# A change to a kernel

A Trainium2 kernel in raw Bass. Each change is traced through the code before it is run; then its result is given, and at the end why.

## The inputs

From the reference program:

~~~python
kernel_name = 'mk_perceiver_d1_seqx_r4_9c0083'
~~~

The reference program's inputs, by name, type and shape:

~~~text
x: float32 [2, 256, 256]
ctx_1024: float32 [2, 4096, 256]
L0_xattn_w_q: float32 [256, 1024]
L0_xattn_w_k: float32 [256, 1024]
L0_xattn_w_v: float32 [256, 1024]
L0_xattn_w_o: float32 [1024, 256]
L0_attn_Wq: float32 [256, 1024]
L0_attn_Wkv: float32 [256, 2048]
L0_attn_Wo: float32 [1024, 256]
L0_attn_pre_proj: float32 [16, 16]
L0_attn_post_proj: float32 [16, 16]
L0_attn_mem_k: float32 [16, 16, 64]
L0_attn_mem_v: float32 [16, 16, 64]
L0_ffn_w_gate: float32 [768, 256]
L0_ffn_w_up: float32 [768, 256]
L0_ffn_w_down: float32 [256, 768]
~~~

## The kernel

This version passes the check below. Parts that the changes do not touch are left out, as marked.

~~~python
from contextlib import ExitStack
import concourse.bass as bass
from concourse import mybir
F32 = mybir.dt.float32
F32R = mybir.dt.float32r
ALU = mybir.AluOpType
ACT = mybir.ActivationFunctionType
X = mybir.AxisListType.X
P = 128
BATCH, SEQ, D = 2, 256, 256
CTX = 4096
HEADS, DH = 16, 64
INNER = HEADS * DH
TOK_TILES = BATCH * SEQ // P
QT = SEQ // P
DC = D // P
PAIRS = HEADS // 2
# ... lines 18 to 28 left out
def wait_past(eng, sem, value):
    if not isinstance(value, int) or value > 0:
        eng.wait_ge(sem, value)
# ... lines 32 to 52 left out
def cross_attention(nc, x, ctx_in, w_q, w_k, w_v, w_o, x_res, ident):
    CHUNK = 512
    STEPS = CTX // CHUNK
    KT = CHUNK // P
    LOAD = 4
    LOADS = CTX // P // LOAD
# ... lines 59 to 61 left out
    A, B = 0, 1
    with ExitStack() as stack:
        r = Resources(nc, stack)
        ctx_rows = r.sbuf("ctx_rows", [P, LOAD, D])
        ctxT_hi = r.sbuf("ctxT_hi", [P, DC, CTX], F32R)
        ctxT_lo = r.sbuf("ctxT_lo", [P, DC, CTX], F32R)
        k_split = r.sbuf("k_split", [P, 2, CTX], F32R)
        k_ones = r.sbuf("k_ones", [P, 2, CTX], F32R)
        v_near = r.sbuf("v_near", [P, HALF, PAIR])
        v_far = r.sbuf("v_far", [P, 2, HALF, PAIR])
        q_twice = r.sbuf("q_twice", [P, 2, SEQ], F32R)
        q_low_max = r.sbuf("q_low_max", [P, 2, SEQ], F32R)
        probs = r.sbuf("probs", [P, 2, 2, KT * SEQ])
        more_rows = [probs[:, n, h, :].rearrange("p (t d) -> p t d", t=LOAD) for n in range(2) for h in range(2)]
        prob_sum = r.sbuf("prob_sum", [P, 2, KT * SEQ])
        xn = prob_sum[:, 0, :].rearrange("p (t d) -> p t d", t=TOK_TILES)
        xnT = r.sbuf("xnT", [P, DC, BATCH * SEQ])
        stats = r.sbuf("stats", [P, TOK_TILES, 6])
        moments = r.sbuf("moments", [P, TOK_TILES, 2])
        power = r.sbuf("power", [P, TOK_TILES])
        w_raw = r.sbuf("w_raw", [P, DC, 4 * PAIR])
        w_hi = r.sbuf("w_hi", [P, DC, 3 * PAIR], F32R)
        w_lo = r.sbuf("w_lo", [P, DC, 3 * PAIR], F32R)
        wq_pair = r.sbuf("wq_pair", [P, DC, 2 * DH])
        wo_pair = r.sbuf("wo_pair", [P, D])
# ... lines 87 to 93 stand in the diff
        score_banks = r.psum("score_banks", [P, 4, CHUNK])
        scores = [score_banks[:, 0:2, :], score_banks[:, 2:4, :]]
        k_ps = [r.psum("k_ps0", [P, CHUNK]), r.psum("k_ps1", [P, CHUNK])]
        v_ps = r.psum("v_ps", [P, CHUNK])
        out_ps = r.psum("out_ps", [P, CHUNK])
        flat_scores = [s[:, :, :].rearrange("p a b -> p (a b)") for s in scores]
        x_loaded = r.sem("x_loaded")
        SLOTS = 1 + len(more_rows)
        ctx_loaded = [r.sem(f"ctx_loaded{slot}") for slot in range(SLOTS)]
        w_loaded = r.sem("w_loaded")
        wo_loaded = r.sem("wo_loaded")
        ones_a = r.sem("ones_a")
        consts_ready = r.sem("consts_ready")
        norm_chain = r.sem("norm_chain")
        inverse_std = r.sem("inverse_std")
        xT_made = r.sem("xT_made")
        xT_copied = r.sem("xT_copied")
        ctxT_made = r.sem("ctxT_made")
        ctx_high = r.sem("ctx_high")
        ctx_low = r.sem("ctx_low")
        w_high = r.sem("w_high")
        w_low = r.sem("w_low")
        wq_copied = r.sem("wq_copied")
# ... lines 117 to 121 left out
        k_staged = r.sem("k_staged")
# ... lines 123 to 126 left out
        pre_made = r.sem("pre_made")
        max_done = r.sem("max_done")
# ... lines 129 to 133 left out
        sum_done = r.sem("sum_done")
        fold_done = r.sem("fold_done")
        pv_done = r.sem("pv_done")
        den_made = r.sem("den_made")
        recip_done = r.sem("recip_done")
        outT_ready = r.sem("outT_ready")
        y_made = r.sem("y_made")
        y_added = r.sem("y_added")
        def v_before(b, i):
            return b * (PAIRS + 1) * STEPS + (0 if is_first(i) else (i + 1) * STEPS)
        def v_pieces(b, i, parity, j):
            for_next = not (isinstance(i, int) and i == PAIRS - 1)
            if is_first(i):
                return [(2 * j, parity, for_next), (2 * j + 1, 1 - parity, False)]
            return [(j, parity, for_next)]
        def v_bank(m):
            return (out_ps, v_ps)[m % 2]
        def slot_of(n):
            slots = [m % SLOTS if m < LOADS else 0 for m in range(n + 1)]
            return slots[n], slots[:n].count(slots[n])
        def rows_of(n):
            slot = slot_of(n)[0]
# ... lines 156 to 168 stand in the diff
            act.wait_ge(ctxT_made, n + 1)
            for c, bank in enumerate(context_banks(n)):
                act.activation(ctxT_hi[:, c, n % LOADS * CHUNK:(n % LOADS + 1) * CHUNK], bank, ACT.Copy
                               ).then_inc(ctx_high, 1)
        def context_low(dve, n):
            keys = slice(n % LOADS * CHUNK, (n % LOADS + 1) * CHUNK)
            for c, bank in enumerate(context_banks(n)):
                dve.wait_ge(ctx_high, DC * n + c + 1)
                dve.tensor_tensor(ctxT_lo[:, c, keys], bank, ctxT_hi[:, c, keys].bitcast(F32), ALU.subtract
                                  ).then_inc(ctx_low, 1)
        def next_group(b, i, j):
            last_pair = isinstance(i, int) and i == PAIRS - 1 and b < BATCH - 1
            return (b + 1) * LOADS + j - 1 if last_pair and j > 0 else None
        def is_first(it):
            return isinstance(it, int) and it == 0
        def last_batch(b, i):
            return b - 1 if is_first(i) else b
        x_tiles = x.rearrange("b (t p) d -> p (b t) d", p=P)
        ctx_tiles = ctx_in.rearrange("b (p t) d -> b p t d", p=P)
        block = stack.enter_context(nc.Block())
        @block.sync
        def _(sp):
            def load_weights(i):
                widths = (PAIR, PAIR, PAIR if isinstance(i, int) and i == PAIRS - 1 else 2 * PAIR)
                for n, (w, width) in enumerate(zip((w_q, w_k, w_v), widths)):
                    sp.dma_start(w_raw[:, :, n * PAIR:n * PAIR + width],
                                 w[:, bass.ds(i * PAIR, width)].rearrange("(c p) n -> p c n", p=P)
                                 ).then_inc(w_loaded, 16)
            sp.dma_start(x_res[:, :, :], x_tiles).then_inc(x_loaded, 16)
            for b in range(BATCH):
                for n in range(b * LOADS, (b + 1) * LOADS):
                    slot, before = slot_of(n)
                    if before > 0:
                        sp.wait_ge(ctxT_made, load_before(n) + 1)
                    tiles = slice(n % LOADS * LOAD, (n % LOADS + 1) * LOAD)
                    sp.dma_start(rows_of(n), ctx_tiles[b, :, tiles, :]).then_inc(ctx_loaded[slot], 16)
                    if n == SLOTS - 1:
                        load_weights(0)
                def body(it, b, i, parity):
                    wait_past(sp, w_low, it)
                    wait_past(sp, wq_copied, it)
                    if not is_first(it):
                        load_weights(i)
                    wait_past(sp, y_made, it)
                    sp.dma_start(wo_pair[:, :], w_o[bass.ds(i * P, P), :]).then_inc(wo_loaded, 16)
                    wait_past(sp, scores_made, 2 * STEPS * it)
                    if is_first(it):
                        sp.wait_ge(consts_ready, 5)
                        sp.wait_ge(ones_a, 1)
                    for j in range(1, STEPS, 2):
                        keys = slice((j - 1) * CHUNK, (j + 1) * CHUNK)
# ... lines 220 to 226 stand in the diff
            pool.memset(ones[:, :], 1.0).then_inc(consts_ready, 1)
            pool.wait_ge(consts_ready, 2)
            pool.memset(k_ones[DH:P, A, :].bitcast(F32), 0.0).then_inc(consts_ready, 1)
            pool.wait_ge(consts_ready, 3)
            invert_std(pool, moments, power, norm_chain, inverse_std)
            pool.wait_ge(inverse_std, 3)
            pool.memset(k_ones[0:DH, B, :].bitcast(F32), 0.0).then_inc(consts_ready, 1)
            pool.wait_ge(consts_ready, 4)
            pool.memset(k_ones[0:1, B, :].bitcast(F32), 1.0).then_inc(consts_ready, 1)
            def body(it, b, i, parity):
                pool.wait_ge(w_high, it + 1)
                pool.tensor_tensor(w_lo[:, :, :], w_raw[:, :, PAIR:], w_hi[:, :, :].bitcast(F32),
                                   ALU.subtract).then_inc(w_low, 1)
                pool.wait_ge(w_low, it + 1)
                for j in range(STEPS):
                    keys = slice(j * CHUNK, (j + 1) * CHUNK)
                    pool.wait_ge(k_staged, STEPS * it + j + 1)
                    pool.wait_ge(k_high, 2 * (STEPS * it + j) + 2)
                    pool.tensor_tensor(k_split[DH:P, A, keys], keys_staged[j % 2][0:DH], k_split[0:DH, A, keys].bitcast(F32),
                                       ALU.subtract).then_inc(k_low[A], 1)
                    pool.tensor_tensor(k_split[0:DH, B, keys], keys_staged[j % 2][DH:P], k_split[DH:P, B, keys].bitcast(F32),
                                       ALU.subtract).then_inc(k_low[B], 1)
                for h in (A, B):
# ... lines 250 to 256 stand in the diff
            act.activation(k_ones[DH:DH + 1, A, :], ones[DH:DH + 1, 0:1].to_broadcast([1, CTX]), ACT.Copy
                           ).then_inc(ones_a, 1)
            def split_weights(it, b, i):
                act.wait_ge(w_loaded, 48 * it + 48)
                wait_past(act, v_made, v_before(b, i))
                act.activation(w_hi[:, :, :], w_raw[:, :, PAIR:], ACT.Copy).then_inc(w_high, 1)
                act.activation(wq_pair[:, :, :], w_raw[:, :, 0:PAIR], ACT.Copy).then_inc(wq_copied, 1)
            def copy_v(b, i, parity, j):
                for m, half, for_next in v_pieces(b, i, parity, j):
                    act.wait_ge(v_made, v_before(b, i) + m + 1)
                    src = v_bank(m)[:, :].rearrange("p (t d) -> p t d", t=V_TILES)
                    tiles = slice(j * V_TILES, (j + 1) * V_TILES)
                    if for_next:
                        act.activation(v_far[:, parity, tiles, :], src[:, :, PAIR:2 * PAIR], ACT.Copy)
# ... lines 271 to 278 stand in the diff
                        act.activation(q_twice[half:half + DH, h, :], v_ps[h * DH:(h + 1) * DH, 0:SEQ],
                                       ACT.Copy).then_inc(q_high, 1)
                for j in range(STEPS + 1):
                    if j < STEPS:
                        keys = slice(j * CHUNK, (j + 1) * CHUNK)
                        act.wait_ge(k_made, STEPS * it + j + 1)
                        ps = k_ps[j % 2]
                        act.activation(k_split[0:DH, A, keys], ps[0:DH, :], ACT.Copy).then_inc(k_high, 1)
                        act.activation(k_split[DH:P, B, keys], ps[DH:P, :], ACT.Copy).then_inc(k_high, 1)
# ... lines 288 to 297 stand in the diff
                    for h in (A, B):
                        n = 2 * (STEPS * it + j) + h
                        act.wait_ge(scores_made, n + 1)
                        if j >= 2 or not is_first(it):
                            act.wait_ge(sum_done, n - 3)
                            act.wait_ge(pv_done, STEPS * it + j - 1)
                        act.activation(probs[:, j % 2, h, :], flat_scores[h], ACT.Exp, scale=SCALE
# ... lines 305 to 310 stand in the diff
                    context_high(act, next_group(b, i, STEPS))
            for b in range(BATCH):
                if b == 0:
                    for n in range(LOADS):
                        context_high(act, n)
# ... lines 316 to 322 stand in the diff
            normalise_rows(dve, x_res, xn, stats, moments, norm_chain, inverse_std)
            def divide(before):
                dve.wait_ge(den_made, before + 1)
                dve.reciprocal(recip, out_ps[:, 0:SEQ]).then_inc(recip_done, 1)
                dve.wait_ge(recip_done, before + 1)
                wait_past(dve, y_made, before)
                dve.tensor_tensor(outT[:, :], out_ps[:, SEQ:2 * SEQ], recip, ALU.mult).then_inc(outT_ready, 1)
            def add_output(before, b):
                dve.wait_ge(y_made, before + 1)
                dst = x_res[:, b * QT:(b + 1) * QT, :]
                dve.tensor_tensor(dst, dst, out_ps[:, :].rearrange("p (t d) -> p t d", t=QT), ALU.add
                                  ).then_inc(y_added, 1)
            def body(it, b, i, parity):
                def low_queries():
                    dve.wait_ge(q_high, 4 * it + 4)
                    dve.tensor_tensor(q_low_max[0:DH, A, :], v_ps[0:DH, 0:SEQ], q_twice[0:DH, A, :].bitcast(F32),
# ... lines 339 to 356 stand in the diff
                dve.tensor_scalar(neg_max[:, :, 0:P:DH], row_max[:, :, :], -1.0, None, ALU.mult
                                  ).then_inc(max_chain, 1)
                dve.wait_ge(maxT_made, it + 1)
                dve.tensor_copy(q_low_max[0:DH, B, :], k_ps[0][0:DH, 0:SEQ]).then_inc(max_ready, 1)
                for j in range(STEPS):
                    for h in (A, B):
                        n = 2 * (STEPS * it + j) + h
                        dve.wait_ge(exp_done, n + 1)
                        if j == 0:
                            dve.tensor_copy(prob_sum[:, h, :], probs[:, 0, h, :]).then_inc(sum_done, 1)
                        else:
                            dve.wait_ge(sum_done, n - 1)
                            dve.tensor_tensor(prob_sum[:, h, :], prob_sum[:, h, :], probs[:, j % 2, h, :], ALU.add
                                              ).then_inc(sum_done, 1)
                    if next_group(b, i, j) is not None:
                        context_low(dve, next_group(b, i, j))
                dve.wait_ge(sum_done, 2 * STEPS * (it + 1))
                half = KT * SEQ // 2
                dve.tensor_tensor(prob_sum[:, :, 0:half], prob_sum[:, :, 0:half], prob_sum[:, :, half:2 * half],
                                  ALU.add).then_inc(fold_done, 1)
                dve.wait_ge(fold_done, 2 * it + 1)
                dve.tensor_tensor(prob_sum[:, :, 0:SEQ], prob_sum[:, :, 0:SEQ], prob_sum[:, :, SEQ:2 * SEQ],
                                  ALU.add).then_inc(fold_done, 1)
                if next_group(b, i, STEPS) is not None:
                    context_low(dve, next_group(b, i, STEPS))
            for b in range(BATCH):
                for n in range(LOADS if b == 0 else 0):
                    context_low(dve, n)
                    if n == 3:
# ... lines 386 to 392 stand in the diff
        def _(pe):
            mm = pe.matmul
            def transpose_context(n):
                slot, before = slot_of(n)
                pe.wait_ge(ctx_loaded[slot], 16 * (before + 1))
                if n >= LOADS:
                    pe.wait_ge(ctx_low, DC * n)
                elif n >= 2:
                    pe.wait_ge(ctx_low, DC * (n - 1))
                for t in range(LOAD):
                    for c in range(DC):
                        last = pe.transpose(context_banks(n)[c][:, t * P:(t + 1) * P],
                                            rows_of(n)[:, t, c * P:(c + 1) * P], ident[:, :])
                last.then_inc(ctxT_made, 1)
            def transpose_x():
                pe.wait_ge(norm_chain, NORMALISED)
                for c in range(DC):
                    for t in range(TOK_TILES):
                        last = pe.transpose(k_ps[c][:, t * P:(t + 1) * P], xn[:, t, c * P:(c + 1) * P], ident[:, :])
                    last.then_inc(xT_made, 1)
            def project_q(it, b):
                pe.wait_ge(wq_copied, it + 1)
                for c in range(DC):
                    last = mm(v_ps[:, 0:SEQ], wq_pair[:, c, :], xnT[:, c, b * SEQ:(b + 1) * SEQ],
                              start=(c == 0), stop=(c == DC - 1))
                last.then_inc(q_made, 1)
            def passes_of():
                return [(w, s, c) for w, s in ((w_hi, ctxT_lo), (w_lo, ctxT_hi), (w_hi, ctxT_hi)) for c in range(DC)]
            def project_k(it, j):
                passes = passes_of()
                for n, (w, s, c) in enumerate(passes):
                    last = mm(k_ps[j % 2][:, :], w[:, c, 0:PAIR], s[:, c, j * CHUNK:(j + 1) * CHUNK],
                              start=(n == 0), stop=(n == len(passes) - 1))
                last.then_inc(k_made, 1)
            def project_v(it, b, i, parity, j, tiles=None):
                passes = passes_of()
                pieces = v_pieces(b, i, parity, j)
                todo = [(piece, t) for piece in pieces for t in range(V_TILES)]
                if tiles is not None:
                    todo = todo[len(todo) // 2:] if tiles else todo[:len(todo) // 2]
                for (m, half, for_next), t in todo:
                    if t == 0 and m == 0:
                        wait_past(pe, y_added, it)
                    elif t == 0 and m == 1:
                        pe.wait_ge(q_low, 2 * it + 2)
                    elif t == 0:
                        pe.wait_ge(v_copied, v_before(b, i) + m - 1)
                    width = 2 * PAIR if for_next else PAIR
                    tile = half * HALF + j * V_TILES + t
                    for n, (w, s, c) in enumerate(passes):
                        last = mm(v_bank(m)[:, t * 2 * PAIR:t * 2 * PAIR + width], s[:, c, tile * P:(tile + 1) * P],
                                  w[:, c, PAIR:PAIR + width], start=(n == 0), stop=(n == len(passes) - 1))
                    if t == V_TILES - 1:
                        last.then_inc(v_made, 1)
            def scores_for_max(it, j):
                keys = slice(j * CHUNK, (j + 1) * CHUNK)
                pe.wait_ge(k_high, 2 * (STEPS * it + j) + 2)
                for qt in range(QT):
                    if j > 0:
                        pe.wait_ge(max_done, QT * (STEPS * it + j - 1) + qt + 1)
                    elif qt == 0:
                        wait_past(pe, exp_done, 2 * STEPS * it)
                    for h in (A, B):
                        rows = slice(h * DH, (h + 1) * DH)
                        last = mm(score_banks[:, 2 * qt + 1 - h, :], q_twice[rows, h, qt * P:(qt + 1) * P],
                                  k_split[rows, h, keys], start=True, stop=True)
                    last.then_inc(pre_made, 1)
# ... lines 460 to 470 left out
            def product_with_v(it, b, i, parity, j):
                if j == 0:
                    pe.wait_ge(v_copied, v_before(b, i) + len(v_pieces(b, i, parity, 0)) * STEPS)
                pe.wait_ge(exp_done, 2 * (STEPS * it + j) + 2)
                for t in range(KT):
                    half, tile = (j * KT + t) // HALF, (j * KT + t) % HALF
                    v = v_near[:, tile, :] if half == parity else v_far[:, 1 - parity, tile, :]
                    for h in (A, B):
                        last = mm(out_ps[h * DH:(h + 1) * DH, SEQ:2 * SEQ], v[:, h * DH:(h + 1) * DH],
                                  probs[:, j % 2, h, t * SEQ:(t + 1) * SEQ],
                                  start=(j == 0 and t == 0), stop=(j == STEPS - 1 and t == KT - 1))
                last.then_inc(pv_done, 1)
            def sum_over_keys(it):
                pe.wait_ge(fold_done, 2 * it + 2)
                for h in (A, B):
                    last = mm(out_ps[h * DH:(h + 1) * DH, 0:SEQ], ones[:, :], prob_sum[:, h, 0:SEQ],
                              start=True, stop=True)
                last.then_inc(den_made, 1)
            def project_output(it):
                pe.wait_ge(outT_ready, it + 1)
                pe.wait_ge(wo_loaded, 16 * (it + 1))
                for qt in range(QT):
# ... lines 493 to 520 stand in the diff
                last.then_inc(maxT_made, 1)
                project_v(it, b, i, parity, STEPS - 1, tiles=0)
                pe.wait_ge(q_low, 2 * it + 2)
                pe.wait_ge(max_ready, 2 * it + 2)
                for h in (A, B):
                    pe.wait_ge(k_copied[h], 8 * STEPS * (it + 1))
                for j in range(STEPS):
                    for h in (A, B):
                        scores_by_keys(it, j, h)
                    if j == 0:
                        project_v(it, b, i, parity, STEPS - 1, tiles=1)
                    if j > 0:
# ... lines 533 to 538 stand in the diff
            for b in range(BATCH):
                for n in range(LOADS if b == 0 else 0):
                    transpose_context(n)
                    if n == 2:
                        transpose_x()
                if b == 0:
# ... lines 545 to 551 stand in the diff
KEYS = MEM + SEQ
ROWS = P // HEADS
GPS = 2
STEP_ROWS = GPS * ROWS
SA_STEPS = SEQ // STEP_ROWS
RING = 3
LOW = -3.0e38
FF = 768
FC = FF // P
BLOCK = 32
NB = FF * D // P // BLOCK
W_MAX = 2.0 ** 3 - 1.0
ROUND = 1.5 * 2.0 ** 23
TINY = 1e-12
WT_BANKS = FF * D // P // 512
GATE, UP, DOWN = range(3)
W_OPS = 9
W_PARTS = 6
def load_ffn_weight(sp, dst, w, loaded):
    sp.dma_start(dst.rearrange("p (t i) -> p t i", t=w.shape[0] // P),
                 w.rearrange("(t p) i -> p t i", p=P)).then_inc(loaded, 16)
def quantise_weight(dve, part, w, scales, chain, done):
# ... lines 574 to 576 left out
    if part == 0:
        dve.tensor_reduce(top, w, X, ALU.max).then_inc(chain, 1)
    elif part == 1:
        dve.tensor_reduce(bottom, w, X, ALU.min).then_inc(chain, 1)
    elif part == 2:
# ... lines 582 to 587 left out
    elif part == 3:
        dve.wait_ge(chain, done + 5)
        dve.tensor_tensor(w, w, inverse.unsqueeze(2).to_broadcast(blocks), ALU.mult).then_inc(chain, 1)
    elif part == 4:
# ... lines 592 to 602 left out
def self_attention(nc, w_q, w_kv, w_o, pre_proj, post_proj, mem_k, mem_v, w_gate, w_up, hidden_wT,
                   x_res, ident):
    with ExitStack() as stack:
        r = Resources(nc, stack)
        shared = r.sbuf("shared", [P, 3 * HEADS * P])
        wq_sb = shared[:, 0:DC * INNER].rearrange("p (c n) -> p c n", c=DC)
        wkv_sb = shared[:, DC * INNER:3 * DC * INNER].rearrange("p (c n) -> p c n", c=DC)
# ... lines 610 to 618 left out
        xnT = normed[:, TOK_TILES * D:].rearrange("p (c n) -> p c n", c=DC)
# ... lines 620 to 623 left out
        q_padded = r.sbuf("q_padded", [P, HEADS, BATCH * SEQ])
        kT = r.sbuf("kT", [P, PAIRS, BATCH, KEYS])
# ... lines 626 to 709 left out
        def _(sp):
            sp.dma_start(wq_sb, w_q.rearrange("(c p) n -> p c n", p=P)).then_inc(wq_in, 16)
            sp.dma_start(wkv_sb, w_kv.rearrange("(c p) n -> p c n", p=P)).then_inc(wkv_in, 16)
            sp.dma_start(proj_sb[:, 0, :], pre_proj).then_inc(small_in, 16)
            sp.dma_start(proj_sb[:, 1, :], post_proj).then_inc(small_in, 16)
            sp.dma_start(memv_sb[:, :, :], mem_v.rearrange("h m d -> m h d")).then_inc(small_in, 16)
            for pair in range(PAIRS):
                sp.dma_start(memk_sb[pair * MEM:(pair + 1) * MEM, :, :],
                             mem_k[2 * pair:2 * pair + 2].rearrange("h m d -> m h d")).then_inc(small_in, 16)
            for n, w in ((GATE, w_gate), (UP, w_up)):
                load_ffn_weight(sp, hidden_w[n], w, hidden_in)
            sp.dma_start(wo_sb[:, :, :], w_o.rearrange("(c p) n -> p c n", p=P)).then_inc(wo_in, 16)
            for b in range(BATCH):
                for t in range(QT):
                    if b > 0:
                        sp.wait_ge(mix_made, (b - 1) * SA_STEPS + (t + 1) * SA_STEPS // QT)
                    for h in range(HEADS):
                        n = (b * QT + t) * PAIRS + h // 2
                        sp.wait_ge(dots_copied[n % 2], n // 2 + 1)
                        keys = dot_keys(t)
                        sp.dma_start(grouped[h * ROWS:(h + 1) * ROWS, t, :, 0:keys],
                                     dots_sb[:, h, 0:keys]).then_inc(regrouped[h // 2], 16)
        @block.gpsimd
        def _(pool):
# ... lines 734 to 749 left out
            for b in range(BATCH):
# ... lines 751 to 755 left out
        def copy_projection(copy, n):
# ... lines 757 to 764 left out
            elif kind == K:
                ins = copy(kT[:, m, :, MEM:KEYS], src.rearrange("p (b n) -> p b n", b=BATCH))
# ... lines 767 to 769 left out
        def copy_dots(eng, scaled_copy, n):
            t = n // PAIRS % QT
            pair = n % PAIRS
            keys = dot_keys(t)
            eng.wait_ge(dots_made, n + 1)
            if n >= PAIRS:
                eng.wait_ge(regrouped[pair], 32 * (n // PAIRS))
# ... lines 777 to 784 left out
        def _(act):
# ... lines 786 to 806 left out
            def copy_scores(b, t):
                for n in range((b * QT + t) * PAIRS, (b * QT + t + 1) * PAIRS, 2):
                    copy_dots(act, scaled_copy, n)
            copy_projections(0, NQK)
            for t in range(QT):
# ... lines 812 to 817 left out
            for b in range(BATCH):
# ... lines 819 to 825 left out
                if b < BATCH - 1:
                    for t in range(QT):
# ... lines 828 to 832 left out
        def _(dve):
            normalise_rows(dve, x_res, xn, stats, moments, norm_chain, inverse_std)
            for c in range(DC):
                dve.wait_ge(xT_made, c + 1)
                dve.tensor_copy(xnT[:, c, :], bank[0][:, c, :]).then_inc(xT_copied, 1)
            dve.tensor_reduce(same_row[:, :], ident[:, :].rearrange("p (h r) -> p r h", r=ROWS), X, ALU.add
# ... lines 839 to 843 left out
            for b in range(BATCH):
# ... lines 845 to 854 left out
            dve.tensor_reduce(row_of[:, :], weighted[:, :], X, ALU.add).then_inc(kron_chain, 1)
# ... lines 856 to 870 left out
            def maximum(n):
# ... lines 872 to 877 left out
                for m, place in enumerate(places):
                    dve.wait_ge(masked, places_until(n) + m + 1)
                    dve.tensor_reduce(top[:, n % RING, m * per:(m + 1) * per], place, X, ALU.max).then_inc(top_done, 1)
# ... lines 881 to 893 left out
            def copy_mixed(n):
                dve.wait_ge(post_made, n + 1)
                ins = dve.tensor_copy(mixed_place(n, mixed_mem), mixed_source(n, MEM, 1, GPS * P))
                if n % SA_STEPS >= SA_STEPS // QT:
                    ins = dve.tensor_copy(mixed_place(n, mixed[1], P), mixed_source(n, P, 1, 0))
                ins.then_inc(mixed_by_dve, 1)
            def copy_scores(b, t):
                for n in range((b * QT + t) * PAIRS + 1, (b * QT + t + 1) * PAIRS, 2):
                    copy_dots(dve, scaled_copy, n)
            copy_projections(0, NQK)
            for t in range(QT):
                copy_scores(0, t)
                copy_projections(NQK + t * NV, NQK + (t + 1) * NV)
            for b in range(BATCH):
# ... lines 908 to 917 left out
                if b < BATCH - 1:
                    for t in range(QT):
                        copy_scores(b + 1, t)
                for n in range(b * QT, (b + 1) * QT):
# ... lines 922 to 925 left out
        def _(pe):
            mm = pe.matmul
            pe.wait_ge(norm_chain, NORMALISED)
            for c in range(DC):
# ... lines 930 to 932 left out
            pe.wait_ge(xT_copied, DC)
# ... lines 934 to 941 left out
            def project(n):
# ... lines 943 to 945 left out
                if n == 3:
                    small_constants()
                    pe.wait_ge(memk_copied, BATCH)
# ... lines 949 to 951 left out
                for c in range(DC):
                    if kind == Q:
                        w, a = wq_sb[:, c, m * P:(m + 1) * P], xnT[:, c, :]
                    elif kind == K:
# ... lines 956 to 959 left out
                    last = mm(projection_bank(n), w, a, start=(c == 0), stop=(c == DC - 1))
                last.then_inc(proj_made, 1)
            def dots(n):
                t, b, pair = n // PAIRS % QT, n // PAIRS // QT, n % PAIRS
# ... lines 964 to 966 left out
                for half in range(2):
                    tokens = (b * QT + t) * P
# ... lines 969 to 971 left out
            def mix(n):
                b, s = n // SA_STEPS, n % SA_STEPS
                keys = step_keys(s)
                if s % (SA_STEPS // QT) == 0:
                    for pair in range(PAIRS):
                        pe.wait_ge(regrouped[pair], 32 * (b * QT + s // (SA_STEPS // QT) + 1))
# ... lines 978 to 984 left out
            def post(n):
# ... lines 986 to 991 left out
                for g in range(GPS):
# ... lines 993 to 995 left out
                    if s >= SA_STEPS // QT:
                        last = mm(bank[n % 2][:, 1, g * P:(g + 1) * P], e[:, MEM + P:KEYS], k, start=True, stop=True)
                last.then_inc(post_made, 1)
            def product_with_v(n):
# ... lines 1000 to 1002 left out
                for half in range(2):
# ... lines 1004 to 1006 left out
                    mm(out[:, 0:SEQ], v_sb[:, b * QT, k * DH:(k + 1) * DH], mixed[0][:, k, :], start=False, stop=False)
                    last = mm(out[:, P:SEQ], v_sb[:, b * QT + 1, k * DH:(k + 1) * DH], mixed[1][:, k, :],
                              start=False, stop=True)
                last.then_inc(out_made, 1)
            def output(n):
                for pair in range(PAIRS):
                    last = mm(bank[2 + n % 2][:, 1, 0:D], outT[:, pair, n % QT * P:(n % QT + 1) * P], wo_sb[:, pair, :],
                              start=(pair == 0), stop=(pair == PAIRS - 1))
                last.then_inc(y_made, 1)
            def all_dots(b, t):
                for n in range((b * QT + t) * PAIRS, (b * QT + t + 1) * PAIRS):
# ... lines 1018 to 1020 left out
            for eng in range(2):
                pe.wait_ge(proj_copied[eng], NQK // 2)
            pe.wait_ge(zeroed, 2)
            for t in range(QT):
# ... lines 1025 to 1027 left out
            for eng in range(2):
                pe.wait_ge(proj_copied[eng], NPROJ // 2)
# ... lines 1030 to 1040 left out
            for b in range(BATCH):
                first = b * SA_STEPS
                for eng in range(2):
                    pe.wait_ge(dots_copied[eng], (b + 1) * QT * PAIRS // 2)
                if b > 0:
                    pe.wait_ge(y_added, b * QT)
# ... lines 1047 to 1053 left out
                if b < BATCH - 1:
                    for t in range(QT):
# ... lines 1056 to 1059 left out
                for n in range(b * QT, (b + 1) * QT):
                    output(n)
def gated_ffn(nc, w_down, hidden_wT, x_res, out, ident):
    A_MAX = 2.0 ** 15 - 1.0
    U_STEPS = 65536.0
    N = BATCH * SEQ
    TOP, BOTH, SCL, INV = FC, FC + 1, FC + 2, FC + 3
    with ExitStack() as stack:
# ... lines 1068 to 1072 left out
        xqT = r.sbuf("xqT", [P, DC, N])
# ... lines 1074 to 1124 left out
        def round_pass(eng, which, m, t):
# ... lines 1126 to 1129 left out
            return eng.tensor_scalar(t, t, one, two, op_one, op_two)
# ... lines 1131 to 1141 left out
        def _(sp):
            load_ffn_weight(sp, w_down_sb[:, :], w_down, w_in)
            for t in range(TOK_TILES):
                sp.wait_ge(y_added, t + 1)
                sp.dma_start(out.rearrange("b (t p) d -> p (b t) d", p=P)[:, t, :], x_res[:, t, :]).then_inc(stored, 16)
            sp.wait_ge(stored, 16 * TOK_TILES)
# ... lines 1148 to 1200 left out
        def _(dve):
            def maximum(which, c):
                n = BEFORE[which] + c
                dve.wait_ge(magnitude_made, n + 1)
                dve.tensor_reduce(limits[:, which, c:c + 1], magnitude[:, n % 4, :], X, ALU.max
                                  ).then_inc(magnitude_read, 1)
            def find_scale(which):
                a = limits[:, which, :]
                dve.wait_ge(magnitude_read, BEFORE[which + 1])
                dve.tensor_reduce(a[:, TOP:TOP + 1], a[:, 0:CHUNKS[which]], X, ALU.max).then_inc(top_found, 1)
# ... lines 1211 to 1216 left out
            def round_pieces(which):
                for m, k in order(which):
# ... lines 1219 to 1221 left out
                    elif m > 0:
# ... lines 1223 to 1237 left out
            for c in range(DC):
# ... lines 1239 to 1283 left out
        def _(pe):
            mm = pe.matmul
            pe.wait_ge(q_chain, ROUNDED[INPUT])
            for c in range(DC):
# ... lines 1288 to 1290 left out
            pe.wait_ge(xqT_copied, DC)
            for n in range(2 * FC):
# ... lines 1293 to 1295 left out
                w = hidden_wT[:, n // FC, :].rearrange("p (c f) -> p c f", c=DC)
                for c in range(DC):
                    last = mm(hidden_bank(n)[:, :], w[:, c, n % FC * P:(n % FC + 1) * P], xqT[:, c, :],
                              start=(c == 0), stop=(c == DC - 1))
                last.then_inc(hidden_made, 1)
                if n >= FC and n % 2 == 1:
# ... lines 1302 to 1305 left out
                    for k in range(4):
                        last = transpose_weight(pe, w_down_sb[:, :], DC, at * 4 + k,
# ... lines 1308 to 1364 left out
~~~

## The check

Each version is built for the chip and then run in the instruction-level simulator with its race detector on. The run must end, and the outputs must be finite and agree with the reference within bounds. A version can fail by a data race, a semaphore race, a deadlock, NaN or inf, wrong values, a read of memory that it has not written, or a refusal by the build. The simulator fills memory that was never written with NaN and refuses most reads of bytes that still belong to an earlier tile.

## Change 1, to the kernel above

~~~diff
--- before.py
+++ after.py
@@ -87,7 +87,7 @@
         step_max = r.sbuf("step_max", [P, QT, 2, STEPS])
         row_max = r.sbuf("row_max", [P, QT, 2])
         neg_max = r.sbuf("neg_max", [P, QT, P])
-        keys_staged = [prob_sum[:, B, n * CHUNK:(n + 1) * CHUNK] for n in range(2)]
+        keys_staged = [probs[:, 0, n, 0:CHUNK] for n in range(2)]
         recip = prob_sum[:, A, 2 * SEQ:3 * SEQ]
         outT = r.sbuf("outT", [P, SEQ])
         ones = r.sbuf("ones", [P, DH])
@@ -156,13 +156,13 @@
             return ctx_rows[:, :, :] if slot == 0 else more_rows[slot - 1]
         def load_before(n):
             return max(m for m in range(n) if slot_of(m)[0] == slot_of(n)[0])
-        def pairs_of_batch(eng, b, body):
-            body(b * PAIRS, b, 0, 0)
-            with eng.Fori(0, PAIRS // 2 - 1) as k:
-                for parity in (1, 0):
-                    i = k * 2 + (2 - parity)
-                    body(b * PAIRS + i, b, i, parity)
-            body((b + 1) * PAIRS - 1, b, PAIRS - 1, 1)
+        def pairs_of_batch(b, body):
+            for i in range(PAIRS):
+                body(b * PAIRS + i, b, i, i % 2)
+        def pair_after(it):
+            return None if it + 1 == BATCH * PAIRS else (it + 1, (it + 1) // PAIRS, (it + 1) % PAIRS)
+        def opened_before(it):
+            return it % PAIRS > 0
         def context_banks(n):
             return [k_ps[c][:, :] if n >= LOADS else scores[n % 2][:, c, :] for c in range(DC)]
         def context_high(act, n):
@@ -220,7 +220,7 @@
                         sp.wait_ge(k_high, 2 * (STEPS * it + j) + 2)
                         sp.dma_start(k_ones[0:DH, A, keys].bitcast(F32), k_split[0:DH, A, keys].bitcast(F32)).then_inc(k_copied[A], 16)
                         sp.dma_start(k_ones[DH:P, B, keys].bitcast(F32), k_split[DH:P, B, keys].bitcast(F32)).then_inc(k_copied[B], 16)
-                pairs_of_batch(sp, b, body)
+                pairs_of_batch(b, body)
         @block.gpsimd
         def _(pool):
             pool.memset(neg_max[:, :, :], 0.0).then_inc(consts_ready, 1)
@@ -250,7 +250,7 @@
                     pool.wait_ge(k_low[h], STEPS * (it + 1))
             pool.wait_ge(consts_ready, 5)
             for b in range(BATCH):
-                pairs_of_batch(pool, b, body)
+                pairs_of_batch(b, body)
         @block.scalar
         def _(act):
             act.wait_ge(consts_ready, 3)
@@ -271,8 +271,6 @@
                     own = v_near[:, tiles, :] if half == parity else v_far[:, half, tiles, :]
                     act.activation(own, src[:, :, 0:PAIR], ACT.Copy).then_inc(v_copied, 1)
             def body(it, b, i, parity):
-                if not is_first(it):
-                    split_weights(it, b, i)
                 act.wait_ge(q_made, it + 1)
                 for h in (A, B):
                     for half in (0, DH):
@@ -288,10 +286,14 @@
                         if j >= 2:
                             for h in (A, B):
                                 act.wait_ge(k_low[h], STEPS * it + j - 1)
+                        elif it > 0:
+                            act.wait_ge(sum_done, 2 * STEPS * it - 2)
+                            act.wait_ge(pv_done, STEPS * it - 1)
                         act.activation(keys_staged[j % 2], ps[:, :], ACT.Copy).then_inc(k_staged, 1)
-                    if j > 2:
-                        copy_v(b, i, parity, j - 3)
-                copy_v(b, i, parity, STEPS - 2)
+                    if j > 4:
+                        copy_v(b, i, parity, j - 5)
+                for j in range(STEPS - 4, STEPS - 1):
+                    copy_v(b, i, parity, j)
                 act.wait_ge(maxT_made, it + 1)
                 act.activation(q_low_max[DH:P, A, :], k_ps[0][DH:P, 0:SEQ], ACT.Copy).then_inc(max_ready, 1)
                 for j in range(STEPS):
@@ -305,6 +307,8 @@
                                        ).then_inc(exp_done, 1)
                     if j == 0:
                         copy_v(b, i, parity, STEPS - 1)
+                    if j == 3 and pair_after(it) is not None:
+                        split_weights(*pair_after(it))
                     if next_group(b, i, j) is not None:
                         context_high(act, next_group(b, i, j))
                 if next_group(b, i, STEPS) is not None:
@@ -316,7 +320,7 @@
                         if n == LOADS - 3:
                             split_weights(0, 0, 0)
                     act.wait_ge(consts_ready, 5)
-                pairs_of_batch(act, b, body)
+                pairs_of_batch(b, body)
         @block.vector
         def _(dve):
             dve.wait_ge(x_loaded, 16)
@@ -339,18 +343,16 @@
                                       ALU.subtract).then_inc(q_low, 1)
                     dve.tensor_tensor(q_low_max[DH:P, B, :], v_ps[DH:P, 0:SEQ], q_twice[DH:P, B, :].bitcast(F32),
                                       ALU.subtract).then_inc(q_low, 1)
-                if not is_first(it):
-                    divide(it - 1)
-                for j in range(STEPS + 1):
-                    if j == 1 and not is_first(it):
+                low_queries()
+                for j in range(STEPS):
+                    for qt in range(QT):
+                        dve.wait_ge(pre_made, QT * (STEPS * it + j) + qt + 1)
+                        dve.tensor_reduce(step_max[:, qt, :, j], score_banks[:, 2 * qt:2 * qt + 2, :], X, ALU.max
+                                          ).then_inc(max_done, 1)
+                    if j == 0 and it > 0:
+                        divide(it - 1)
+                    if j == 2 and it > 0:
                         add_output(it - 1, last_batch(b, i))
-                    if j > 0:
-                        for qt in range(QT):
-                            dve.wait_ge(pre_made, QT * (STEPS * it + j - 1) + qt + 1)
-                            dve.tensor_reduce(step_max[:, qt, :, j - 1], score_banks[:, 2 * qt:2 * qt + 2, :], X, ALU.max
-                                              ).then_inc(max_done, 1)
-                    if j == 2:
-                        low_queries()
                 dve.wait_ge(max_done, 2 * STEPS * (it + 1))
                 dve.tensor_reduce(row_max[:, :, :], step_max[:, :, :, :], X, ALU.max).then_inc(max_chain, 1)
                 dve.wait_ge(max_chain, 2 * it + 1)
@@ -386,7 +388,7 @@
                         for c in range(DC):
                             dve.wait_ge(xT_made, c + 1)
                             dve.tensor_copy(xnT[:, c, :], k_ps[c][:, :]).then_inc(xT_copied, 1)
-                pairs_of_batch(dve, b, body)
+                pairs_of_batch(b, body)
             divide(BATCH * PAIRS - 1)
             add_output(BATCH * PAIRS - 1, BATCH - 1)
         @block.tensor
@@ -493,28 +495,35 @@
                     last = mm(out_ps[:, qt * D:(qt + 1) * D], outT[:, qt * P:(qt + 1) * P], wo_pair[:, :],
                               start=True, stop=True)
                 last.then_inc(y_made, 1)
-            def body(it, b, i, parity):
+            def open_pair(it, b, i):
                 project_q(it, b)
-                if not is_first(it):
-                    sum_over_keys(it - 1)
                 pe.wait_ge(w_low, it + 1)
-                for j in range(STEPS):
-                    if j >= 2:
-                        pe.wait_ge(k_staged, STEPS * it + j - 1)
-                    if is_first(i):
+                for j in range(2):
+                    if i == 0:
                         pe.wait_ge(ctx_low, DC * (j + 1 if b == 0 else (b + 1) * LOADS))
                     project_k(it, j)
-                    if j == 1 and not is_first(it):
+            def body(it, b, i, parity):
+                if not opened_before(it):
+                    open_pair(it, b, i)
+                for j in range(2, STEPS):
+                    pe.wait_ge(k_staged, STEPS * it + j - 1)
+                    if i == 0:
+                        pe.wait_ge(ctx_low, DC * (j + 1 if b == 0 else (b + 1) * LOADS))
+                    project_k(it, j)
+                    if j == 2 and i == 0:
+                        pe.wait_ge(ctx_low, DC * (b + 1) * LOADS)
+                    scores_for_max(it, j - 2)
+                    if j == 2 and it > 0:
+                        sum_over_keys(it - 1)
+                    if j == 4 and it > 0:
                         project_output(it - 1)
-                    if j == 1 and is_first(i):
-                        pe.wait_ge(ctx_low, DC * (b + 1) * LOADS)
-                    if j > 0:
-                        scores_for_max(it, j - 1)
-                    if j > 2:
-                        project_v(it, b, i, parity, j - 3)
+                    if j > 4:
+                        project_v(it, b, i, parity, j - 5)
+                scores_for_max(it, STEPS - 2)
+                project_v(it, b, i, parity, STEPS - 5)
                 scores_for_max(it, STEPS - 1)
-                project_v(it, b, i, parity, STEPS - 3)
-                project_v(it, b, i, parity, STEPS - 2)
+                for j in range(STEPS - 4, STEPS - 1):
+                    project_v(it, b, i, parity, j)
                 pe.wait_ge(max_chain, 2 * it + 2)
                 for qt in range(QT):
                     last = pe.transpose(k_ps[0][:, qt * P:(qt + 1) * P], neg_max[:, qt, :], ident[:, :])
@@ -533,6 +542,8 @@
                         product_with_v(it, b, i, parity, j - 1)
                     if next_group(b, i, j) is not None:
                         transpose_context(next_group(b, i, j))
+                if pair_after(it) is not None and opened_before(it + 1):
+                    open_pair(*pair_after(it))
                 product_with_v(it, b, i, parity, STEPS - 1)
                 if next_group(b, i, STEPS) is not None:
                     transpose_context(next_group(b, i, STEPS))
@@ -545,7 +556,7 @@
                     pe.wait_ge(xT_copied, DC)
                     pe.wait_ge(consts_ready, 5)
                     pe.wait_ge(ones_a, 1)
-                pairs_of_batch(pe, b, body)
+                pairs_of_batch(b, body)
             sum_over_keys(BATCH * PAIRS - 1)
             project_output(BATCH * PAIRS - 1)
 MEM = 16
~~~

### Trace

1. Hunks in the diff's order.
 - `keys_staged` moves from `prob_sum[:, B, ...]` to `probs[:, 0, n, 0:CHUNK]`.
 - `pairs_of_batch` becomes a Python loop with integer `i`; `pair_after` and `opened_before` are new.
 - SP, Pool, ACT, DVE and PE call the new form.
 - ACT: `split_weights` leaves the head of `body` and goes after the exps of `j == 3` for the following pair. Staging at j = 0, 1 gains waits on `sum_done` and `pv_done`. `copy_v` lags by 5 instead of 3.
 - DVE: `low_queries` comes first, `divide(it - 1)` after the reduces of step 0, `add_output(it - 1)` after those of step 2.
 - PE: `open_pair` (project_q and project_k 0, 1) may run before the last `product_with_v` of the previous pair. `sum_over_keys`, `project_output` and `project_v` shift.

2. New home of `keys_staged`. Do earlier readers of `probs[:, 0]` finish before ACT writes it? At pair `it`, steps j = 0 and 1 wait for `sum_done >= 16*it - 2` and `pv_done >= 8*it - 1`. The last use of buffer 0 in pair it-1 is step 6, whose sums are numbers 16*it-3 and 16*it-2, and whose product is number 8*it-1. Both readers are covered. For j >= 2 the `k_low` waits at `STEPS * it + j - 1` cover the Pool read of chunk j-2. In pair 0 the same bytes were `more_rows`; the context transposes precede `k_made` on PE, so they are read out by then.

3. `open_pair(it+1)` and PSUM. `project_q` writes `v_ps[:, 0:SEQ]`. `product_with_v(it, ..., 0)` has already waited for every `v_copied` of pair it, so ACT has left `v_ps`. `project_k(it+1, 0)` writes `k_ps[0]`, whose maxT readers ended at the wait `pe.wait_ge(max_ready, 2 * it + 2)`. `k_ps[1]` last held chunk 7, read by ACT before its `max_ready` increment. At a batch end, `opened_before(8)` is `8 % 8 > 0`, false, so the context transposes of pair 7 do not meet an early opening in `k_ps`.

4. `out_ps` chain in pair it. PE at j = 2 issues scores_for_max 0, then `sum_over_keys(it - 1)`. DVE reduces step 0, then divides on `den_made`. PE at j = 4 issues scores 2, then `project_output`, waiting for `outT_ready`. DVE reduces step 2, then adds on `y_made`. PE at j = 5 issues scores 3, which need the step 2 maxima (before the add on DVE), then `project_v` 0 on `y_added >= it`. No cycle arises here.

5. `copy_v` against `project_v`. ACT copies pieces 0..3 at j = 5..8, then 4..6, then 7. PE makes 0, 1, 2 at j = 5..7, then 3, then 4..6. Piece 0 needs only chunks up to 5 on PE, and ACT has staged those first. `project_v` m >= 2 waits for `v_copied` of m-2, copied in the same order. The order agrees.

6. The moved `split_weights`, for an inner pair. At it = 0, j = 3, ACT calls `split_weights(1, 0, 1)`. It waits for `w_loaded >= 96` and `v_made >= v_before(0, 1) = 16`. Pair 0 makes 16 pieces, the last at PE's j = 0 of the score loop. SP body(1) opens with `w_low >= 1` and `wq_copied >= 1`, then issues `load_weights(1)` before its `y_made` wait. SP reaches body(1) when the `k_high` waits of body(0) pass, so the load comes in time. At it = 1 the load for pair 2 follows SP's `y_made >= 1` and the copies of pair 1; PE issues that y at j = 4 of pair 1, before ACT's exps. This passes too.

7. The moved `split_weights`, at the batch boundary. At it = 7, `pair_after(7)` is `(8, 1, 0)`, not None, so ACT at j = 3 calls `split_weights(8, 1, 0)`. Its first line waits for `w_loaded >= 48 * 8 + 48 = 432`. Who supplies it? Only `load_weights` increments `w_loaded`, 48 per call. Pairs 0..7 give 384. The ninth call is in SP body(8).

8. What precedes SP body(8)? SP's loop for b = 1 first goes through n = 8..15, issuing context loads. LOADS = 4096/128/4 = 8 and SLOTS = 5, so each n >= 8 uses slot 0. For n = 9..15, `load_before(n)` is n-1, so SP waits for `ctxT_made >= n`. `if n == SLOTS - 1` matches only n = 4, so no weight load sits inside this loop for b = 1. Load 15 therefore needs `ctxT_made >= 15`, the transpose of group 14.

9. When is group 14 transposed? `next_group(0, 7, j)` gives 8 at j = 1, 9 at j = 2, 10 at j = 3, 14 at j = 7. `transpose_context(n)` waits for `ctx_low >= DC * n`. `context_low(n)` on DVE waits for `ctx_high >= DC*n + c + 1`, which ACT's `context_high(n)` raises.

10. ACT at it = 7: j = 1 runs `context_high` 8, j = 2 runs 9. At j = 3 the new call stands ahead of `context_high(act, next_group(b, i, j))`, so ACT stalls before group 10. PE may transpose group 10 once `ctx_low` is 20. Group 11 needs 22, which needs `context_low(10)`, which needs ACT's `context_high(10)`. `ctxT_made` stops at 11. SP may issue load 11 but waits for 12 before load 12.

11. The ring closes: ACT waits for `w_loaded` 432 from SP; SP waits for `ctxT_made` 12 from PE; PE waits for `ctx_low` 22 from DVE; DVE waits for `ctx_high` 21 from ACT, behind the stalled wait. The Trainium skill states that the ScalarE queue is strict FIFO, so `context_high(10)` cannot overtake the weight split. The removed call at the head of body(8) came after all context work of pair 7, which kept the old order free of this ring.

12. Remaining places. `w_hi` and `wq_pair` rewrites are guarded by `v_made` and the earlier `q_made`. `q_twice` is rewritten only after ACT's last exp, hence after `scores_made`. The body of `scores_by_keys` is left out, so its own waits are not judged.

13. Weighing: no race or unwritten read was found in the printed lines of pairs 0..7. The ring at pair 7 is certain on every schedule, since its waits cannot be met in any timing. The forecast is that the run hangs at the boundary between batch 0 and batch 1.

Verdict before the run: it deadlocks (chance of passing: 3 in 100).

### Result

The version deadlocked.

~~~text
DeadlockException: Deadlock detected!
simulate(): machine quiescent with 43 timeline(s) still parked — deadlock:
  core 0 I-2203: parked on SemWait { wait: SyncWait { sync_type: semaphore, id: 107, ant_name: Some("w_loaded"), wait_mode: sem_ge_imm, wait_value: Some(432), wait_reg: None }, receive_overhead_ns: 4 }
  core 0 I-252: parked on SemWait { wait: SyncWait { sync_type: semaphore, id: 115, ant_name: Some("ctxT_made"), wait_mode: sem_ge_imm, wait_value: Some(12), wait_reg: None }, receive_overhead_ns: 0 }
  core 0 I-4246: parked on SemWait { wait: SyncWait { sync_type: semaphore, id: 116, ant_name: Some("ctx_high"), wait_mode: sem_ge_imm, wait_value: Some(21), wait_reg: None }, receive_overhead_ns: 7 }
  core 0 I-733: parked on SemWait { wait: SyncWait { sync_type: semaphore, id: 118, ant_name: Some("w_high"), wait_mode: sem_ge_imm, wait_value: Some(9), wait_reg: None }, receive_overhead_ns: 35 }
  core 0 I-8810: parked on SemWait { wait: SyncWait { sync_type: semaphore, id: 117, ant_name: Some("ctx_low"), wait_mode: sem_ge_imm, wait_value: Some(22), wait_reg: None }, receive_overhead_ns: 29 }
[cut]
~~~

## Trying a fix

Steps 7 to 11 found it: `w_loaded` 432 is ACT's, `ctxT_made` 12 SP's, `ctx_low` 22 PE's, `ctx_high` 21 DVE's; Pool's `w_high` 9 follows. The list is cut. Pair 8's split must follow pair 7's context copies; PE's `opened_before` guard already marks that boundary.

~~~diff
--- before.py
+++ after.py
@@ -272,4 +272,6 @@
                     act.activation(own, src[:, :, 0:PAIR], ACT.Copy).then_inc(v_copied, 1)
             def body(it, b, i, parity):
+                if not is_first(it) and not opened_before(it):
+                    split_weights(it, b, i)
                 act.wait_ge(q_made, it + 1)
                 for h in (A, B):
@@ -308,5 +310,5 @@
                     if j == 0:
                         copy_v(b, i, parity, STEPS - 1)
-                    if j == 3 and pair_after(it) is not None:
+                    if j == 3 and opened_before(it + 1):
                         split_weights(*pair_after(it))
                     if next_group(b, i, j) is not None:
~~~

Only pair 8 splits at its head, after `context_high` 15, so SP gets through load 15 and issues the ninth weight load. The count 432 and `v_before(1, 0)` = 72 are then both reachable, and each pair still splits once. For pair 15 `opened_before(16)` is false, so nothing is split past the end. Batch 1 has not run with the new order and left-out waits could hide a fault, but its inner pairs repeat those of batch 0. Chance of passing: 88 in 100.

The patched version passed the check.

The run confirms that the ring is gone and that batch 1 passes in the new order; the patched version was not run on a chip. The patch cures the fault and gives up only the early weight split for pair 8. "Pair 8's split must follow pair 7's context copies" is too strong: load 15 waits for `ctxT_made` 15 and the transpose of group 14 for `ctx_low` 28, so only the copies through group 13 must come first. SP's order is another place to mend, since `w_raw` is free once `w_low` and `wq_copied` reach 8.

## Why change 1 failed

The deciding rule is the code's wait arithmetic, with the strict FIFO that the Trainium skill gives for ScalarE: a wait placed ahead of work that its own supplier still needs cannot be met. Before the change the split at the head of ACT's `body` protected these lines, since all context work of the pair before stood ahead of it. A chip would hang too, since the waits cannot be met there either; not run.

The trace in hindsight. The forecast was right, and steps 7 to 11 decided it. The 384 is counted from the code and the message prints the awaited values. The result settles that the ring closes at pair 7. It leaves open what the failing version would do in later pairs, as they were not run there; the patched version went through them and passed. Step 12 left the waits inside `scores_by_keys` unjudged, as its body is left out; the patched version ran with the same body, which settles nothing about the chip. The trace named no second fault, and the run of the patched version showed none.

To carry over. When a wait moves earlier on one in-order engine, check, at outer-loop boundaries too, whether the queue that supplies what it awaits must first wait, directly or through other engines, for work that this engine still owes behind that wait.
